# A change to a kernel

A Trainium2 kernel in raw Bass. Each change is traced through the code before it is run; then its result is given, and at the end why.

## The inputs

From the reference program:

~~~python
kernel_name = 'mk_adaln_ffn_d2_seqx_r4_f29fa9'
~~~

The reference program's inputs, by name, type and shape:

~~~text
x: float32 [8, 256, 1024]
condB_thresholds: float32 [8]
condB_deltas: float32 [8]
condB_zeropoints: float32 [8]
itok_B_0_2: int32 [8]
L0_ffn_router_w: float32 [4, 1024]
L0_ffn_A: float32 [4, 16, 1024]
L0_ffn_B: float32 [4, 1024, 16]
L1_cond_W: float32 [1024, 1024]
L1_cond_lora_A: float32 [5, 1024, 32]
L1_cond_lora_B_w: float32 [1024, 32]
L1_ffn_gate: float32 [8, 16]
L1_ffn_kernel: float32 [1024, 1024]
L1_ffn_bias: float32 [1024]
L1_ffn_lora_A: float32 [16, 32, 1024]
L1_ffn_lora_B: float32 [16, 1024, 32]
L1_ffn_lora_A_shared: float32 [32, 1024]
L1_ffn_lora_B_shared: float32 [1024, 32]
~~~

## The kernel

This version passes the check below. Parts that the changes do not touch are left out, as marked.

~~~python
import numpy as np
import concourse.bass as bass
from concourse import mybir
F32 = mybir.dt.float32
F32R = mybir.dt.float32r
I16 = mybir.dt.int16
I32 = mybir.dt.int32
U8 = mybir.dt.uint8
ALU = mybir.AluOpType
ACT = mybir.ActivationFunctionType
AX = mybir.AxisListType.X
P = 128
BATCH = 8
TOK = 256
TT = TOK // P
D = 1024
KT = D // P
G = 8
E, R0 = 4, 16
ER = E * R0
RT = ER + E
R = 32
NL = 16
RG = P // NL
NG = R // RG
LAB = 5
HALF = D // 2
HALVES = 2
STEPS = HALVES * KT
BG = P // R
LEVELS = 63.0
TOP_K = 2.0
ZSLOTS = 4
KPARTS = 4
WARM, WARMUPS = 256, 7
LORA0 = 4.0
LORA1 = 0.5
def build(nc, a, out_t, itok):
    arena = [(nc.sbuf_base + 31) // 32 * 32]
    def place(name, shape, dt, at=None, after=0):
        size = int(np.prod(shape[1:])) * mybir.dt.size(dt)
        size = (size + 31) // 32 * 32
        if at is None:
            at = arena[0]
            arena[0] += size
        t = nc.alloc_sbuf_tensor_at(name, shape, dt, offset=at + after)
        return t[:], at
# ... lines 48 to 81 left out
    before, _ = place("before", [P, TT, E, E], F32)
# ... lines 83 to 111 left out
    bu, _ = place("bu", [P, 2, 2 * R], F32)
    ubp, ubp_at = place("ubp", [P, KT, 2, 2 * R], F32R)
    bwp, _ = place("bwp", [P, KT * 2 * R + R], F32R, ubp_at)
    bwp_k = bwp[:, 0:KT * 2 * R].rearrange("p (k c) -> p k c", k=KT)
    cbd, _ = place("cbd", [P, BATCH // BG, P], F32, zt_at, TOK * 4)
    bdmask, _ = place("bdmask", [P, P], F32, zt_at, P * 4)
    betp, _ = place("betp", [P, KT, 2 * ER], F32R, bet_at)
    assert arena[0] <= nc.sbuf_usable_end, (arena[0], nc.sbuf_usable_end)
    t_dram = nc.dram_tensor("t_dram", (R, BATCH, D), F32).ap()
    u_dram = nc.dram_tensor("u_dram", (BATCH, P, KT, R), F32).ap()
    bank = [nc.alloc_psum_tensor(f"bank{i}", [P, HALF], F32)[:] for i in range(8)]
    obank, sbank, cols = bank[0:4], bank[4:6], bank[0:5]
    zbank, midbank, zsum = bank[6], bank[7], bank[5]
    vbank, cbank = [midbank, zbank], midbank
    kfirst = [obank[0], obank[1], obank[2], obank[3], sbank[1], zbank]
    tbank = [midbank, zbank]
    ubank = [(obank[3] if i == 1 else sbank[0])[:, 0:BATCH * R] for i in range(KT)]
    kbank = [kfirst + [obank[1], obank[2]], [zbank if o == KT - 2 else sbank[1] for o in range(KT)]]
    mgbank = midbank[:, HALF // 2:HALF]
    sem = nc.alloc_semaphore
    bdmask_in, ident_in, before_in, ab_in, bw_in, itok_in, alt_in, ra_in = (
        sem(n) for n in ("bdmask_in", "ident_in", "before_in", "ab_in", "bw_in", "itok_in", "alt_in", "ra_in"))
    lb_in = [sem(f"lb_in{g}") for g in range(NG)]
    xq_in = [sem("xq_in0"), sem("xq_in1")]
    k2_in, w_in, bet_in = sem("k2_in"), [sem("w_in0"), sem("w_in1")], sem("bet_in")
    bias_in, x_done, filled, last_stored = sem("bias_in"), sem("x_done"), sem("filled"), sem("last_stored")
    ones_made, bias_hi_made, bias_made, taken = sem("ones_made"), sem("bias_hi_made"), sem("bias_made"), sem("taken")
    lora_in = [sem(f"lora_in{g}") for g in range(NG)]
    small_in, warm_made = sem("small_in"), sem("warm_made")
    k_part_in = [sem(f"k_part_in{i}") for i in range(KPARTS)]
# ... lines 142 to 154 left out
    vfull, v_lo_made, v_made, v_copied = sem("vfull"), sem("v_lo_made"), sem("v_made"), sem("v_copied")
    bwp_padded, bwp_hi_made, bwp_made = sem("bwp_padded"), sem("bwp_hi_made"), sem("bwp_made")
    t_made = sem("t_made")
    kfull, k_sum, kp_hi_made, kp_lo_made = sem("kfull"), sem("k_sum"), sem("kp_hi_made"), sem("kp_lo_made")
# ... lines 159 to 168 left out
    bet_hi_made, bet_lo_made, bpfull, bp_made = sem("bet_hi_made"), sem("bet_lo_made"), sem("bpfull"), sem("bp_made")
    bp_lo_made, bp_copied = sem("bp_lo_made"), sem("bp_copied")
    mg_zeroed = sem("mg_zeroed")
    bufull, bu_made, bu_step, bu_summed = sem("bufull"), sem("bu_made"), sem("bu_step"), sem("bu_summed")
    zfull, zt_made = sem("zfull"), sem("zt_made")
    ub_hi_made, ub_lo_made, z_copied, eye_made = sem("ub_hi_made"), sem("ub_lo_made"), sem("z_copied"), sem("eye_made")
    XPARTS = 2
    XK = KT // XPARTS
    RING = len(obank)
    CRING = len(cols)
    TILES = TT * HALVES
    OWN = BATCH * TILES - HALVES
    ZADD = 1
    AHEAD, HOLD = 2, 2
    LAGS = [(3, 4, 6, 7, 9, 10), (3, 4, 5, 5, 5, 6), (2, 4, 4, 6, 7, 8), (2, 3, 3, 4, 4, 6), (2, 4, 5, 6, 7, 8), (2, 3, 4, 5, 6, 8), (1, 2, 2, 4, 5, 6), (2, 2, 2, 2, 4, 5)]
    TAKEN = [0, 1, 1, 2, 2, 2, 1, 1, 0, 1, 1, 1, 1, 1, 1, 1, 1, 2]
    ORDER = [(c, g) for c in range(BATCH) for g in range(G)]
    SLOTS = STEPS + BATCH * KT
    LAST = STEPS + BATCH * KT - 8
    rest, room = len(ORDER) - AHEAD - sum(TAKEN), LAST + 1 - len(TAKEN)
    TAKEN += [(i + 1) * rest // room - i * rest // room for i in range(room)]
    TAKEN += [0] * (SLOTS - len(TAKEN))
    starts = [AHEAD + sum(TAKEN[:i]) for i in range(SLOTS + 1)]
    GROUPS = [ORDER[starts[i]:starts[i + 1]] for i in range(SLOTS)] + [[]]
    DONE = [max([-1] + [i for i in range(SLOTS) if (c, G - 1) in GROUPS[i]]) for c in range(BATCH)]
    MID, RANK, EXP, GATE, TURN, OUT = {}, {}, {}, {}, {}, {}
    for c, d in enumerate(DONE):
        mid_at, rank_at, exp_at, gate_at, turn_at, out_at = LAGS[c]
        MID[d + mid_at], RANK[d + rank_at], EXP[d + exp_at], GATE[d + gate_at], TURN[d + turn_at] = c, c, c, c, c
        OUT[d + out_at if c < ZSLOTS else max(d + out_at, STEPS + (c - ZSLOTS + 1) * KT)] = c
    OUT = {c: at for at, c in OUT.items()}
    OUT_AT = OUT
    OUT = {at: c for c, at in OUT_AT.items()}
    XAT, UHAT, ULAT, BUAT, ZAT, ZLAT = (0, 1), 2, 3, 4, 5, 7
    V_AT = (4, 10)
    AB_PARTS = [(0, slice(0, D)), (1, slice(0, HALF)), (1, slice(HALF, D))]
    LOADS = STEPS - 2
    TLAG = 3
    def step_of(m):
        return m if m < KT else m + 2
    def load_of(n):
        return n if n < KT else 2 * KT - 1 - n if n < KT + 2 else n - 2
    def tile_of(n):
        return n if n < KT else STEPS - 1 - n
    def side(n):
        return n % 2 if n < KT else (n + 1) % 2
    def former(m):
        return {KT: KT - 1, KT + 1: KT - 2}.get(m, m - 2)
    ZEND = [max(b * KT, OUT_AT[b] - STEPS, 4) for b in range(BATCH)]
    CLOSE = [max(b * KT + 1, ZEND[b] + HOLD) for b in range(BATCH)]
    LAG = 3
    TAKE = [max(2 * q + 1, CLOSE[q // TILES]) + LAG for q in range(BATCH * TILES)]
    READ = [0, 0] + [DONE[c - 2] + 2 for c in range(2, BATCH)]
    STORE = [TAKE[(i + 1) * HALVES - 1] + 1 for i in range(BATCH * TT - 1)]
    FILLS = (2, 3)
    def slot(b, j):
        return STEPS + b * KT + j
    HOMES = [[0, 1, 2, 3]]
# ... lines 227 to 229 left out
    def acc(c):
        return HOMES[c][0]
    def turn(c, g):
        return HOMES[c][0 if g == 0 else 1 + (g - 1) % 3]
    def group(g):
        return slice(G - 1 - g, G - g)
    x_v, w_v, k_v = a["xt"], a["w"], a["k"]
    KO = KT // KPARTS
    with nc.allow_non_contiguous_dma(reason="rows of 1 KB and small constants"), nc.Block() as block:
        @block.gpsimd
        def _(pool):
            def quant_input(c):
                if c == 1:
                    pool.wait_ge(w_in[0], 16 * 2)
                if c >= 2:
                    pool.wait_ge(levels_made, (c - 1) * G)
                    pool.wait_ge(abs_made, c - 1)
                pool.dma_start(xq[:, c % 2], x_v[c]).then_inc(xq_in[c % 2], 16)
            def fill(b):
                rows = a["bias"][0:1].to_broadcast([TT * P, D])
                pool.dma_start(out_t[b].rearrange("t p d -> (t p) d"), rows).then_inc(filled, 16)
            def add_tile(b, t):
                pool.wait_ge(filled, 16 * BATCH)
                pool.wait_ge(taken, b * TILES + (t + 1) * HALVES)
                pool.dma_start(out_t[b, t], ost[:, t], accum_op=ALU.add).then_inc(out_stored[t], 16)
            def x_round(c):
                if c == 1:
                    pool.wait_ge(ofull, STEPS)
                elif c == 2:
                    pool.wait_ge(x_lo_made, XPARTS)
                else:
                    pool.wait_ge(x_done, c - 2)
                pool.dma_start(x_hi[c % 3], x_v[c]).then_inc(x_hi_in[c % 2], 16)
            def x_rest(c, p):
                part = slice(p * XK, (p + 1) * XK)
                pool.wait_ge(x_neg_made, (c - 1) * XPARTS + p + 1)
                pool.dma_start(x_lo[:, c % 2, part], x_v[c][:, part], accum_op=ALU.add).then_inc(x_lo_in, 16)
            for c in range(1, BATCH):
                if READ[c] < STEPS:
# ... lines 269 to 287 left out
        def _(sp):
# ... lines 289 to 310 left out
            def table_rows(g):
                sp.wait_ge(t_made, HALVES * (g + 1))
                at = g // 2 * 2 * R
                sp.dma_start(t_dram[g * RG:(g + 1) * RG].rearrange("r b d -> (r b) d"), tst[at:at + 2 * R, g % 2]).then_inc(t_stored[g], 16)
            def adapters(b):
                s = b % 2
                sp.dma_start(ub[:, s, :, 0:R], u_dram[b]).then_inc(ub_in[s], 16)
                sp.dma_start(ub[:, s, :, R:2 * R], a["al"][bass.ds(label[b], 1)].rearrange("o p k r -> p (o k) r")).then_inc(ub_in[s], 16)
            def rows(b):
                sp.dma_start(tb[0:R, b % 2], t_dram[:, b]).then_inc(tb_in[b % 2], 16)
            def u_store(i):
                sp.wait_ge(u_made, i + 1)
                sp.dma_start(u_dram[:, :, i].rearrange("b p r -> p b r"), ust[:, i % 2].rearrange("p (b r) -> p b r", b=BATCH)).then_inc(u_stored[i % 2], 16)
# ... lines 324 to 371 left out
        def _(act):
            def magnitude(c):
                if c:
                    act.wait_ge(masked, c * (G - 1))
                nc.scalar.activation(absx, xq[:, c % 2], ACT.Abs).then_inc(abs_made, 1)
            def levels(c, g):
                if g == 0 and c == 0:
                    act.wait_ge(x_first_in, 16)
                elif g == 0:
                    act.wait_ge(xq_in[c % 2], 16 * ((c + 1) // 2))
                if c * G + g >= 2:
                    act.wait_ge(raised, c * G + g - 1)
                nc.scalar.activation(level[:, g % 2], xq[:, c % 2], ACT.Copy, scale=inv[:, group(g)]).then_inc(levels_made, 1)
            def raise_levels(c, g):
                act.wait_ge(levels_made, c * G + g + 1)
                if g == 3 and c == 0:
                    act.wait_ge(ab_lo_made, len(AB_PARTS))
                if g == 3 and c:
                    act.wait_ge(mid_made, c)
                elif g >= 4:
                    act.wait_ge(merged, c * (G - 1) + g - 3)
                elif c and g < 3:
                    act.wait_ge(merged, c * (G - 1) + g - 2)
                nc.scalar.activation(val[:, turn(c, g)], level[:, g % 2], ACT.Relu, bias=shift[:, group(g)],
                                     scale=par[:, 1, group(g)]).then_inc(raised, 1)
            def quant(c, g):
                if g + 1 < G:
                    levels(c, g + 1)
                elif c + 1 < BATCH:
                    levels(c + 1, 0)
                raise_levels(c, g)
                if c and g == 0:
                    magnitude(c)
            def weight_hi(m):
                n = step_of(m)
                act.wait_ge(w_in[side(n)], 16 * (m // 2 + 1))
                if n >= 2:
                    act.wait_ge(ofull, n - 1)
                nc.scalar.activation(w_hi[side(n)], wst[side(n)], ACT.Copy).then_inc(w_hi_made, 1)
            def kp_split(h):
                for o in range(KT):
                    act.wait_ge(k_sum, h * KT + o + 1)
                    if h == 1 and o < KT - 1:
                        act.wait_ge(kp_read, o + 1)
                    elif h == 1:
                        act.wait_ge(ofull, KT)
                    if h == 1:
                        act.wait_ge(vfull, 1)
                    nc.scalar.activation(kp_hi[:, o], kst[:, o], ACT.Copy).then_inc(kp_hi_made, 1)
            def v_lo_rows(h):
                act.wait_ge(vfull, h + 1)
                for g in range(2):
                    act.wait_ge(t_stored[g], 16)
                nc.scalar.activation(tb[R:2 * R, 0, h * HALF:(h + 1) * HALF], vbank[h][0:R], ACT.Copy, scale=LORA1).then_inc(v_lo_made, 1)
            def v_copy():
                act.wait_ge(v_made, HALVES)
                nc.scalar.activation(tb[R:2 * R, 1], tb[R:2 * R, 0], ACT.Copy).then_inc(v_copied, 1)
            def bwp_hi():
                act.wait_ge(bw_in, 16)
                nc.scalar.activation(bwp_k[:, :, R:2 * R], bw[:, :, 0:R], ACT.Copy).then_inc(bwp_hi_made, 1)
            def gate_exp(c):
                act.wait_ge(gap_made, c + 1)
                nc.scalar.activation(expo, gap, ACT.Exp).then_inc(exp_made, 1)
            def gated_out(c):
                act.wait_ge(mgt_full, c + 1)
                if c >= ZSLOTS:
                    act.wait_ge(ofull, STEPS + (c - ZSLOTS + 1) * TILES)
                nc.scalar.activation(zt[2 * R:P, c % ZSLOTS], mgbank[ER:2 * ER, 0:TOK], ACT.Copy).then_inc(mgt_made, 1)
            def x_part(p):
                act.wait_ge(xs_in, 16)
                act.wait_ge(ofull, STEPS)
                part = slice(p * XK, (p + 1) * XK)
                nc.scalar.activation(x_hi[0][:, part], xs[:, part], ACT.Copy).then_inc(x_hi_made, 1)
            def x_neg(c, p):
                act.wait_ge(x_hi_in[c % 2], 16 * ((c + 1) // 2))
                if c == 1:
                    act.wait_ge(ofull, STEPS)
                else:
                    act.wait_ge(x_done, c - 1)
                part = slice(p * XK, (p + 1) * XK)
                nc.scalar.activation(x_lo[:, c % 2, part], x_hi[c % 3][:, part].bitcast(F32), ACT.Copy, scale=-1.0).then_inc(x_neg_made, 1)
            def ub_hi(c):
                act.wait_ge(ub_in[c % 2], 32 * (c // 2 + 1))
                if c:
                    act.wait_ge(z_read, c)
                    act.wait_ge(bufull, c)
                else:
                    act.wait_ge(vfull, HALVES)
                nc.scalar.activation(ubp[:, :, 0], ub[:, c % 2], ACT.Copy).then_inc(ub_hi_made, 1)
            def z_copy(c):
                act.wait_ge(z_read, c + 1)
                if c >= ZSLOTS:
                    act.wait_ge(ofull, STEPS + (c - ZSLOTS + 1) * TILES)
                nc.scalar.activation(zt[0:2 * R, c % ZSLOTS], zbank[2 * R:P, 0:TOK], ACT.Copy).then_inc(z_copied, 1)
                if c:
                    act.wait_ge(zt_made, c)
                else:
                    act.wait_ge(bias_made, 1)
                nc.scalar.activation(zs, zbank[0:2 * R, 0:TOK], ACT.Copy).then_inc(z_copied, 1)
            def eyes():
                act.wait_ge(ident_made, 1)
                for i in range(2):
                    last = nc.scalar.activation(bu[0:2 * R, i], ident[0:2 * R, 0:2 * R].bitcast(F32), ACT.Copy)
                last.then_inc(eye_made, 1)
            def bu_out(c):
                act.wait_ge(bufull, c + 1)
                if c >= 2:
                    act.wait_ge(zfull, c - 1)
                nc.scalar.activation(bu[2 * R:P, c % 2], zsum[0:ER, TOK:TOK + 2 * R], ACT.Copy).then_inc(bu_made, 1)
            def bp_lo_out():
                for h in range(HALVES):
                    act.wait_ge(bpfull, h + 1)
                    for g in range(2, NG):
                        act.wait_ge(t_stored[g], 16)
                    nc.scalar.activation(tb[2 * R:P, 0, h * HALF:(h + 1) * HALF], sbank[h][0:ER], ACT.Copy).then_inc(bp_lo_made, 1)
            def bp_copy():
                act.wait_ge(bp_made, HALVES)
                nc.scalar.activation(tb[2 * R:P, 1], tb[2 * R:P, 0], ACT.Copy).then_inc(bp_copied, 1)
            def bias_hi():
                act.wait_ge(bias_in, 16)
                nc.scalar.activation(bias, bias_raw, ACT.Copy).then_inc(bias_hi_made, 1)
            def out_tile(n):
                c, (t, h) = n // TILES, divmod(n % TILES, HALVES)
                act.wait_ge(ofull, STEPS + n + 1)
                if c:
                    act.wait_ge(out_stored[t], 16 * c)
                nc.scalar.activation(ost[:, t, h * HALF:(h + 1) * HALF], cols[n % CRING], ACT.Copy).then_inc(taken, 1)
            def rows_out(n):
                g, h = divmod(n, HALVES)
                act.wait_ge(tfull, n + 1)
                at = g // 2 * 2 * R
                nc.scalar.activation(tst[at:at + 2 * R, g % 2, h * HALF:(h + 1) * HALF], tbank[g % 2][h * 2 * R:(h + 1) * 2 * R],
                                     ACT.Copy).then_inc(t_made, 1)
            for m in range(KT // 4):
                act.wait_ge(afull, m + 1)
# ... lines 507 to 512 left out
            for part in AB_PARTS:
                nc.scalar.activation(ab[(slice(None),) + part], ab_raw[(slice(None),) + part], ACT.Copy).then_inc(ab_hi_made, 1)
            weight_hi(0)
            kp_split(0)
            bwp_hi()
            act.wait_ge(ident_in, 16)
            nc.scalar.activation(ident, ident_raw, ACT.Copy).then_inc(ident_made, 1)
            def u_out(n):
                act.wait_ge(ufull, n + 1)
                if n >= 2:
                    act.wait_ge(u_stored[n % 2], 16 * (n // 2))
                nc.scalar.activation(ust[:, n % 2], ubank[n], ACT.Copy).then_inc(u_made, 1)
            act.wait_ge(tables, 1)
            def p_out(n):
                act.wait_ge(ofull, n + 1)
                h, i = n // KT, tile_of(n)
                nc.scalar.activation(p_hi[:, h, i], obank[n % RING], ACT.Copy).then_inc(p_hi_made, 1)
            levels(0, 0)
            raise_levels(0, 0)
            act.wait_ge(bwp_made, 1)
            weight_hi(1)
            u_out(0)
            p_out(0)
            for i in range(HALVES):
                rows_out(i)
            magnitude(0)
            levels(0, 1)
            u_out(1)
            raise_levels(0, 1)
            weight_hi(2)
            levels(0, 2)
            for n in range(STEPS):
                if n > 1 and n + 1 < STEPS and n + 1 not in (KT, KT + 1):
                    weight_hi(load_of(n + 1))
                if n == KT:
                    u_out(n - 1)
                if n > 1:
                    p_out(n - 1)
                if 1 < n <= NG:
                    for i in range(HALVES):
                        rows_out((n - 1) * HALVES + i)
# ... lines 554 to 559 left out
                if n == STEPS - 1:
                    act.wait_ge(ofull, STEPS - 1)
                    act.wait_ge(bet_in, 16)
                    nc.scalar.activation(betp[:, :, ER:2 * ER], bet[:, :, ER:2 * ER], ACT.Copy).then_inc(bet_hi_made, 1)
                if n in OUT:
                    gated_out(OUT[n])
# ... lines 566 to 572 left out
                for c, g in GROUPS[n + 1]:
                    quant(c, g)
                if n in EXP:
                    gate_exp(EXP[n])
            p_out(STEPS - 1)
            for p in range(XPARTS):
                x_part(p)
            ub_hi(0)
            for c, g in GROUPS[STEPS + 1]:
                quant(c, g)
            bp_lo_out()
            eyes()
            for q in range(BATCH * KT + LAG + 1):
                b, j = divmod(q, KT)
                if q == 2:
                    z_copy(0)
                if b + 1 < BATCH and j == ZLAT:
                    z_copy(b + 1)
                if q == 2:
                    bp_copy()
                if q == 3:
                    bu_out(0)
                for n in range(BATCH * TILES):
                    if TAKE[n] == q:
                        out_tile(n)
                if slot(b, j) in OUT:
                    gated_out(OUT[slot(b, j)])
                if 0 < q < BATCH * KT:
                    for c, g in GROUPS[slot(b, j) + 1]:
                        quant(c, g)
                if slot(b, j) in EXP:
                    gate_exp(EXP[slot(b, j)])
                if b + 1 < BATCH and j in XAT:
                    x_neg(b + 1, XAT.index(j))
                if b + 1 < BATCH and j == UHAT:
                    ub_hi(b + 1)
                if b + 1 < BATCH and j == BUAT:
# ... lines 610 to 614 left out
        def _(dve):
            def value(c, g):
                dve.wait_ge(raised, c * G + g + 1)
                v = val[:, turn(c, g)]
                nc.vector.tensor_scalar(v, v, width[:, group(g)], unshift[:, group(g)], ALU.min, ALU.add).then_inc(valued, 1)
            def mask(c, g):
                if g == 1:
                    if c:
                        dve.wait_ge(merged, c * (G - 1))
                elif g >= 3:
                    dve.wait_ge(merged, c * (G - 1) + g - 2)
                nc.vector.tensor_scalar(inside[:, g % 2], absx, thr[:, group(g)], None, ALU.is_gt).then_inc(masked, 1)
            def merge(c, g):
                dve.wait_ge(valued, c * G + g + 1)
                dve.wait_ge(masked, c * (G - 1) + g)
                if g == 1:
                    dve.wait_ge(begun, c + 1)
                else:
                    dve.wait_ge(merged, c * (G - 1) + g - 1)
                nc.vector.copy_predicated(val[:, acc(c)], inside[:, g % 2], val[:, turn(c, g)]).then_inc(merged, 1)
            def begin(c):
                dve.wait_ge(valued, c * G + 1)
                dve.wait_ge(abs_made, c + 1)
                nc.vector.scalar_tensor_tensor(val[:, acc(c)], absx, thr[:, group(0)], val[:, acc(c)],
                                               ALU.is_gt, ALU.mult).then_inc(begun, 1)
            def quant(c, g):
                value(c, g)
                if g == 0:
                    begin(c)
                if g + 1 < G:
                    mask(c, g + 1)
                if g:
                    merge(c, g)
            def weight_lo(m):
                n = step_of(m)
                dve.wait_ge(w_hi_made, m + 1)
                if n >= 2:
                    dve.wait_ge(ofull, n - 1)
                nc.vector.tensor_tensor(w_lo[side(n)], wst[side(n)], w_hi[side(n)].bitcast(F32), ALU.subtract).then_inc(w_lo_made, 1)
            def v_add(h):
                dve.wait_ge(v_lo_made, h + 1)
                row = tb[R:2 * R, 0, h * HALF:(h + 1) * HALF]
                nc.vector.scalar_tensor_tensor(row, vbank[h][R:2 * R], LORA1, row, ALU.mult, ALU.add).then_inc(v_made, 1)
            def bp_add(h):
                dve.wait_ge(bp_lo_made, h + 1)
                at = slice(h * HALF, (h + 1) * HALF)
                nc.vector.tensor_tensor(tb[2 * R:P, 0, at], sbank[h][ER:2 * ER], tb[2 * R:P, 0, at], ALU.add).then_inc(bp_made, 1)
            def k_add(h, o):
                if h:
                    dve.wait_ge(k2_in, 16)
                else:
                    dve.wait_ge(k_part_in[o // KO], 16)
                dve.wait_ge(kfull, h * KT + o + 1)
                nc.vector.tensor_tensor(kst[:, o], kbank[h][o], kst[:, o], ALU.add).then_inc(k_sum, 1)
            def kp_lo_part(h):
                if h:
                    dve.wait_ge(vfull, 1)
                for o in range(KT):
                    dve.wait_ge(kp_hi_made, h * KT + o + 1)
                    nc.vector.tensor_tensor(kp_lo[:, o], kst[:, o], kp_hi[:, o].bitcast(F32), ALU.subtract).then_inc(kp_lo_made, 1)
# ... lines 675 to 684 left out
            nc.vector.tensor_tensor(gmix, gate_rep.unsqueeze(1).to_broadcast([P, RG, BATCH]),
                                    gsel.unsqueeze(2).to_broadcast([P, RG, BATCH]), ALU.mult).then_inc(gmix_made, 1)
            nc.vector.memset(mg[:, :, 0:ER], 0.0).then_inc(mg_zeroed, 1)
            GATE_STEPS = 10
            def then(ins, n):
                ins.then_inc(gate_step, 1)
                dve.wait_ge(gate_step, n)
            def order(c):
                n = c * GATE_STEPS
                mid = midbank[:, 0:TT * RT].rearrange("p (t m) -> p t m", t=TT)
                dve.wait_ge(mid_made, c + 1)
                dve.wait_ge(before_in, 16)
                logits = mid[:, :, ER:RT]
                mine = lg.unsqueeze(3).to_broadcast([P, TT, E, E])
                other = lg.unsqueeze(2).to_broadcast([P, TT, E, E])
                nc.vector.tensor_copy(lg, logits).then_inc(gate_step, 1)
                nc.vector.reduce_max(best, logits, AX).then_inc(gate_step, 1)
                dve.wait_ge(gate_step, n + 1)
                nc.vector.tensor_tensor(ties, other, mine, ALU.is_equal).then_inc(gate_step, 1)
                nc.vector.tensor_tensor(beats, other, mine, ALU.is_gt).then_inc(gate_step, 1)
                dve.wait_ge(gate_step, n + 2)
                nc.vector.tensor_tensor(gap, lg, best.unsqueeze(2).to_broadcast([P, TT, E]), ALU.subtract).then_inc(gap_made, 1)
                dve.wait_ge(gate_step, n + 3)
                nc.vector.tensor_tensor(ties, ties, before, ALU.mult).then_inc(gate_step, 1)
                dve.wait_ge(gate_step, n + 5)
                nc.vector.tensor_tensor(beats, beats, ties, ALU.add).then_inc(gate_step, 1)
                dve.wait_ge(gate_step, n + 6)
                nc.vector.reduce_sum(rank, beats, AX).then_inc(gate_step, 1)
# ... lines 713 to 725 left out
            def x_part(p):
                dve.wait_ge(x_hi_made, p + 1)
                part = slice(p * XK, (p + 1) * XK)
                nc.vector.tensor_tensor(x_lo[:, 0, part], xs[:, part], x_hi[0][:, part].bitcast(F32),
                                        ALU.subtract).then_inc(x_lo_made, 1)
            def ub_lo(c):
                dve.wait_ge(ub_hi_made, c + 1)
                nc.vector.tensor_tensor(ubp[:, :, 1], ub[:, c % 2], ubp[:, :, 0].bitcast(F32), ALU.subtract).then_inc(ub_lo_made, 1)
            for m in range(KT // 4, KT // 2):
                dve.wait_ge(afull, m + 1)
# ... lines 736 to 740 left out
            def ab_lo(n):
                dve.wait_ge(ab_hi_made, n + 1)
                at = (slice(2 * R, 3 * R) if n else slice(R, 2 * R),) + AB_PARTS[n]
                nc.vector.tensor_tensor(ab[at], ab_raw[at], ab[at].bitcast(F32), ALU.subtract).then_inc(ab_lo_made, 1)
# ... lines 745 to 753 left out
                last = nc.vector.scalar_tensor_tensor(cbd[:, q], cbank[:, q * P:(q + 1) * P], LORA1, bdmask, ALU.mult, ALU.mult)
            last.then_inc(cbd_made, 1)
            ab_lo(2)
            dve.wait_ge(bwp_hi_made, 1)
            nc.vector.tensor_tensor(bwp_k[:, :, 0:R], bw[:, :, 0:R], bwp_k[:, :, R:2 * R].bitcast(F32), ALU.subtract).then_inc(bwp_made, 1)
            value(0, 0)
            weight_lo(1)
            begin(0)
            mask(0, 1)
            quant(0, 1)
            def ranks(k):
                if k in RANK:
                    order(RANK[k])
                if k in GATE:
                    gate(GATE[k])
            def p_out(n):
                dve.wait_ge(p_hi_made, n + 1)
                h, i = n // KT, tile_of(n)
                if n < KT:
                    dve.wait_ge(tfull, n // HALVES * HALVES + HALVES)
                nc.vector.tensor_tensor(p_lo[:, h, i], obank[n % RING], p_hi[:, h, i].bitcast(F32), ALU.subtract).then_inc(ofree, 1)
            for n in range(STEPS):
                if 1 < n < KT:
                    k_add(1, n - 2)
                if n == KT:
                    k_add(1, KT - 1)
                    kp_lo_part(1)
                if n and n + 1 < STEPS and n + 1 not in (KT, KT + 1):
                    weight_lo(load_of(n + 1))
                if n:
                    p_out(n - 1)
                if n - 1 in V_AT:
                    v_add(V_AT.index(n - 1))
                if n == STEPS - 1:
                    dve.wait_ge(bet_hi_made, 1)
                    nc.vector.tensor_tensor(betp[:, :, 0:ER], bet[:, :, 0:ER], betp[:, :, ER:2 * ER].bitcast(F32), ALU.subtract).then_inc(bet_lo_made, 1)
                if n == KT - 1:
                    k_add(1, n - 1)
                for c, g in GROUPS[n]:
                    quant(c, g)
                ranks(n)
            p_out(STEPS - 1)
            for p in range(XPARTS):
                x_part(p)
            ub_lo(0)
            dve.wait_ge(bias_hi_made, 1)
            nc.vector.tensor_tensor(bias[R:2 * R], bias_raw[R:2 * R], bias[R:2 * R].bitcast(F32),
                                    ALU.subtract).then_inc(bias_made, 1)
            def bu_add(c):
                dve.wait_ge(bu_made, c + 1)
                row = bu[2 * R:P, c % 2]
                nc.vector.tensor_tensor(row, zsum[ER:2 * ER, TOK:TOK + 2 * R], row, ALU.add).then_inc(bu_step, 1)
                dve.wait_ge(bu_step, c + 1)
                nc.vector.tensor_tensor(row, zsum[ER:2 * ER, TOK + 2 * R:TOK + 4 * R], row, ALU.add).then_inc(bu_summed, 1)
            def z_sum(c):
                dve.wait_ge(zfull, c + 1)
                dve.wait_ge(z_copied, 2 * (c + 1))
                nc.vector.tensor_tensor(zt[0:2 * R, c % ZSLOTS], zsum[0:2 * R, 0:TOK], zs, ALU.add).then_inc(zt_made, 1)
            for b in range(BATCH):
                for j in range(KT):
                    if b * KT + j - ZADD in ZEND:
                        z_sum(ZEND.index(b * KT + j - ZADD))
                    if b == 0 and j == 4:
                        bu_add(0)
                    if b + 1 < BATCH and j == BUAT + 1:
                        bu_add(b + 1)
                    ranks(slot(b, j))
                    for c, g in GROUPS[slot(b, j)]:
                        quant(c, g)
                    if b == 0 and j == 0:
                        for h in range(HALVES):
                            bp_add(h)
                    if b + 1 < BATCH and j == ULAT:
                        ub_lo(b + 1)
        @block.tensor
        def _(pe):
            mm = nc.tensor.matmul
            gm = gmix.rearrange("p r b -> p (r b)")
            def keep_warm(n):
                for _ in range(n):
                    mm(obank[3][:, 0:WARM], warm[:, 0:P], warm, start=True, stop=True)
            pe.wait_ge(warm_made, 1)
            keep_warm(WARMUPS)
            pe.wait_ge(gmix_made, 1)
            def k_update(h, o):
                if h == 0 and o >= len(kfirst):
                    pe.wait_ge(k_sum, o - len(kfirst) + 2)
                elif h and o == 0:
                    pe.wait_ge(ab_lo_made, len(AB_PARTS))
                    pe.wait_ge(k_sum, KT)
                elif h and o == KT - 1:
                    pe.wait_ge(k_sum, KT + o - 1)
                elif h and o < KT - 2:
                    pe.wait_ge(k_sum, KT + o)
                elif h:
                    pe.wait_ge(t_made, HALVES * NG)
                mm(kbank[h][o], ab[:, 0, o * P:(o + 1) * P], ab[:, 1, h * HALF:(h + 1) * HALF],
                   start=True, stop=True).then_inc(kfull, 1)
            def v_product(h):
                pe.wait_ge(bwp_padded, 1)
                pe.wait_ge(t_made, NG * HALVES)
                pe.wait_ge(bwp_made, 1)
                pe.wait_ge(kp_lo_made, (h + 1) * KT)
                for o in range(KT):
                    mm(vbank[h][0:3 * R], bwp[:, 2 * R * o:2 * R * o + 3 * R], kp_hi[:, o], start=o == 0, stop=False)
                    last = mm(vbank[h][0:3 * R], bwp[:, 2 * R * o:2 * R * o + 3 * R], kp_lo[:, o], start=False, stop=o == KT - 1)
                last.then_inc(vfull, 1)
            for g in range(NG):
                pe.wait_ge(lora_in[g], 16)
                for o in range(KT):
# ... lines 864 to 875 left out
            def u_product(n):
                pe.wait_ge(w_in[n % 2], 16 * (n // 2 + 1))
                if n >= 2:
                    pe.wait_ge(u_made, n)
                for o in range(KT):
                    if n == 0 and o == 2:
                        pe.wait_ge(ab_lo_made, 2)
                        for k in range(len(kfirst)):
                            k_update(0, k)
                    mm(ubank[n], wst[n % 2][:, o], aefft[:, o], start=o == 0, stop=False)
            def u_adapters(n):
                pe.wait_ge(alt_in, 16 * BATCH)
                pe.wait_ge(cbd_made, 1)
                for q in range(BATCH // BG):
                    last = mm(ubank[n][:, q * P:(q + 1) * P], alt[:, q, n * P:(n + 1) * P], cbd[:, q],
                              start=False, stop=q == BATCH // BG - 1)
                last.then_inc(ufull, 1)
            def table_product(n):
                g, h = divmod(n, HALVES)
                pe.wait_ge(lb_in[g], 16)
                if g == 0:
                    pe.wait_ge(cbd_made, 1)
                elif g == 1:
                    pe.wait_ge(k_sum, KT)
                else:
                    pe.wait_ge(t_made, HALVES * (g - 1))
                mm(tbank[g % 2][h * 2 * R:(h + 1) * 2 * R], gm, lb[:, g, h * HALF:(h + 1) * HALF], start=True, stop=True).then_inc(tfull, 1)
            def mid(c):
                pe.wait_ge(merged, (c + 1) * (G - 1))
                pe.wait_ge(ra_in, 16)
                if c:
                    pe.wait_ge(mgt_made, c)
                else:
                    pe.wait_ge(v_made, 1)
                for t in range(TT):
                    for k in range(KT):
                        last = mm(midbank[:, t * RT:(t + 1) * RT], val[:, acc(c), k, t * P:(t + 1) * P], ra[:, k],
                                  start=k == 0, stop=k == KT - 1)
                last.then_inc(mid_made, 1)
            def gated_turn(c):
                pe.wait_ge(mg_made, c + 1)
                if c == 0:
                    pe.wait_ge(mg_zeroed, 1)
                for t in range(TT):
                    last = mm(mgbank[:, t * P:(t + 1) * P], mg[:, t], ident.bitcast(F32), start=True, stop=True)
                last.then_inc(mgt_full, 1)
            def bu_begin(c):
                pe.wait_ge(ub_lo_made, c + 1)
                if c:
                    pe.wait_ge(zt_made, c)
                    pe.wait_ge(bu_summed, c)
                else:
                    pe.wait_ge(bp_made, HALVES)
                for k in range(KT):
                    last = mm(zsum[:, TOK:TOK + 4 * R], betp[:, k], ubp[:, k].rearrange("p h c -> p (h c)"), start=k == 0, stop=k == KT - 1)
                last.then_inc(bufull, 1)
            def z_begin(c):
                t = c % 2
                if c:
                    pe.wait_ge(z_copied, 2 * c)
                pe.wait_ge(ub_lo_made, c + 1)
                if c:
                    pe.wait_ge(x_hi_in[c % 2], 16 * ((c + 1) // 2))
                    pe.wait_ge(x_lo_in, 16 * c * XPARTS)
                else:
                    pe.wait_ge(x_lo_made, XPARTS)
                for k in range(KT):
                    both = ubp[:, k].rearrange("p h c -> p (h c)")
                    mm(zbank[:, 0:TOK], both, x_hi[c % 3][:, k], start=k == 0, stop=False)
                    last = mm(zbank[:, 0:TOK], both, x_lo[:, t, k], start=False, stop=k == KT - 1)
                last.then_inc(z_read, 1)
            def z_end(c):
                pe.wait_ge(eye_made, 1)
                pe.wait_ge(bu_summed, c + 1)
                pe.wait_ge(z_copied, 2 * c + 1)
                pe.wait_ge(mgt_made, c + 1)
                if c:
                    pe.wait_ge(zt_made, c)
                else:
                    pe.wait_ge(bp_made, HALVES)
                mm(zsum[0:2 * R, 0:TOK], bu[:, c % 2], zt[:, c % ZSLOTS], start=True, stop=True).then_inc(zfull, 1)
            def first_tile():
                pe.wait_ge(w_lo_made, 1)
# ... lines 959 to 962 left out
                for o in range(KT):
# ... lines 964 to 967 left out
                    pe.wait_ge(kp_lo_made, o + 1)
                    last = mm(obank[0], w_hi[0][:, o], kp_lo[:, o], start=False, stop=o == KT - 1)
                last.then_inc(ofull, 1)
            for n in range(STEPS):
                h, i = n // KT, tile_of(n)
                if n < KT - 1:
                    if n != 1:
                        u_product(n)
                    if n:
                        u_adapters(n)
                    else:
                        for k in range(len(kfirst), KT):
                            k_update(0, k)
                if n == KT - 1:
                    k_update(1, n - 1)
                if h == 0 and n in MID:
                    mid(MID[n])
                if n == 0:
                    first_tile()
                else:
                    pe.wait_ge(w_lo_made, load_of(n) + 1)
                    if n >= RING:
                        pe.wait_ge(ofree, n - RING + 1)
                    for o in range(KT):
                        if n == KT:
                            pe.wait_ge(kp_lo_made, h * KT + o + 1)
                        mm(obank[n % RING], w_hi[side(n)][:, o], kp_hi[:, o], start=o == 0, stop=False)
                        mm(obank[n % RING], w_hi[side(n)][:, o], kp_lo[:, o], start=False, stop=False)
                        if o == KT - 2 and i * P // HALF == h:
                            pe.wait_ge(ident_made, 1)
                            mm(obank[n % RING][:, i * P % HALF:i * P % HALF + P], ident, ident, start=False, stop=False)
                        last = mm(obank[n % RING], w_lo[side(n)][:, o], kp_hi[:, o], start=False, stop=o == KT - 1)
                        if n == KT - 1 and o < KT - 1:
                            last.then_inc(kp_read, 1)
                        if n == KT - 1 and o == KT - 2:
                            k_update(1, n)
                    last.then_inc(ofull, 1)
                if n == 0:
                    u_adapters(0)
                if n < NG:
                    for i in range(HALVES):
                        table_product(n * HALVES + i)
                if n == KT - 1:
                    u_product(n)
                    u_adapters(n)
                if 0 < n < KT - 1:
                    k_update(1, n - 1)
                if n in V_AT:
                    v_product(V_AT.index(n))
                if n in MID and h:
                    mid(MID[n])
                if n in TURN:
                    gated_turn(TURN[n])
            pe.wait_ge(bet_lo_made, 1)
            pe.wait_ge(k_sum, HALVES * KT)
            for h in range(HALVES):
                for o in range(KT):
                    k = tile_of(h * KT + o)
                    pe.wait_ge(ofree, h * KT + o + 1)
                    mm(sbank[h], betp[:, k], p_hi[:, h, k], start=o == 0, stop=False)
                    last = mm(sbank[h], betp[:, k], p_lo[:, h, k], start=False, stop=o == KT - 1)
                last.then_inc(bpfull, 1)
            def close(n):
                c, (t, h) = n // TILES, divmod(n % TILES, HALVES)
                mm(cols[n % CRING], zt[:, c % ZSLOTS, t * P:(t + 1) * P], tb[:, c % 2, h * HALF:(h + 1) * HALF],
                   start=False, stop=True).then_inc(ofull, 1)
            for q in range(BATCH * KT):
# ... lines 1035 to 1042 left out
                if part == 0:
                    if n < RING:
                        pe.wait_ge(ofree, STEPS)
                    elif n < CRING:
                        pe.wait_ge(bp_made, HALVES)
                    else:
                        pe.wait_ge(taken, n - CRING + 1)
# ... lines 1050 to 1052 left out
                        pe.wait_ge(ones_made, 1)
                        pe.wait_ge(bias_made, 1)
                    mm(o, ones, bias[:, h * HALF:(h + 1) * HALF], start=True, stop=False)
                for k in range(part * KT // 2, (part + 1) * KT // 2):
                    mm(o, x_hi[b % 3][:, k, at], p_hi[:, h, k], start=k == 0 and n < OWN, stop=False)
                    mm(o, x_hi[b % 3][:, k, at], p_lo[:, h, k], start=False, stop=False)
                    last = mm(o, x_lo[:, s, k, at], p_hi[:, h, k], start=False, stop=False)
                if j == KT - 1:
                    last.then_inc(x_done, 1)
                if q == 1:
                    z_begin(0)
                if q == 2:
                    bu_begin(0)
                if q in ZEND:
                    z_end(ZEND.index(q))
                if q in CLOSE:
                    c = CLOSE.index(q)
                    pe.wait_ge(zt_made, c + 1)
                    pe.wait_ge(tb_in[c % 2], 16 * (c // 2 + 1))
                    pe.wait_ge(v_made, HALVES)
                    pe.wait_ge(v_copied, 1)
                    pe.wait_ge(bp_made, HALVES)
                    if c:
                        pe.wait_ge(bp_copied, 1)
# ... lines 1077 to 1088 left out
def kernel(**inputs):
# ... lines 1090 to 1094 left out
    before = np.broadcast_to((i4[None, :] < i4[:, None]).astype(np.float32), (P, TT, E, E))
    arrays = {
        "xt": c(v["x"].reshape(BATCH, TOK, KT, P).transpose(0, 3, 2, 1)),
        "small": c(np.concatenate([
            np.broadcast_to(np.concatenate([v["condB_thresholds"], v["condB_deltas"], v["condB_zeropoints"]]), (P, 3 * G)),
            np.tile(v["L1_ffn_gate"].T, (RG, 1)), (i16[:, None] // NL == np.arange(RG)[None, :]).astype(np.float32)], axis=1)),
        "ra": c(np.concatenate([v["L0_ffn_A"].reshape(ER, D), v["L0_ffn_router_w"]]).reshape(RT, KT, P).transpose(2, 1, 0)),
        "bet": c(np.tile(v["L0_ffn_B"].reshape(E, KT, P, R0).transpose(2, 1, 0, 3).reshape(P, KT, ER), (1, 1, 2))),
        "w": c(v["L1_cond_W"].reshape(KT, P, KT, P).transpose(2, 1, 0, 3)),
        "k": c(v["L1_ffn_kernel"].reshape(KT, P, HALVES, HALF).transpose(2, 1, 0, 3)),
        "ab": c(np.tile(np.stack([v["L1_ffn_lora_A_shared"], v["L1_ffn_lora_B_shared"].T], 1), (3, 1, 1))),
        "la": c(v["L1_ffn_lora_A"].transpose(1, 0, 2).reshape(NG, P, D).transpose(1, 0, 2)),
        "lb": c(v["L1_ffn_lora_B"].transpose(2, 0, 1).reshape(NG, P, D).transpose(1, 0, 2)),
        "bw": c(np.tile(v["L1_cond_lora_B_w"].reshape(KT, P, R).transpose(1, 0, 2), (1, 1, BG))),
# ... lines 1109 to 1117 left out
    aps = {k: nc.dram_tensor(f"{k}_in", x.shape, mybir.dt.from_np(x.dtype), kind="ExternalInput").ap() for k, x in arrays.items()}
    out_t = nc.dram_tensor("out_t", (BATCH, TT, P, D), F32, kind="ExternalOutput").ap()
# ... lines 1120 to 1124 left out
~~~

## The check

Each version is built for the chip and then run in the instruction-level simulator with its race detector on. The run must end, and the outputs must be finite and agree with the reference within bounds. A version can fail by a data race, a semaphore race, a deadlock, NaN or inf, wrong values, a read of memory that it has not written, or a refusal by the build. The simulator fills memory that was never written with NaN and refuses most reads of bytes that still belong to an earlier tile.

## Change 1, to the kernel above

~~~diff
--- before.py
+++ after.py
@@ -126,7 +126,7 @@
     kfirst = [obank[0], obank[1], obank[2], obank[3], sbank[1], zbank]
     tbank = [midbank, zbank]
     ubank = [(obank[3] if i == 1 else sbank[0])[:, 0:BATCH * R] for i in range(KT)]
-    kbank = [kfirst + [obank[1], obank[2]], [zbank if o == KT - 2 else sbank[1] for o in range(KT)]]
+    kbank = [kfirst + [obank[1], obank[2]], [zbank if o in (4, 6) else sbank[1] for o in range(KT)]]
     mgbank = midbank[:, HALF // 2:HALF]
     sem = nc.alloc_semaphore
     bdmask_in, ident_in, before_in, ab_in, bw_in, itok_in, alt_in, ra_in = (
@@ -180,11 +180,11 @@
     OWN = BATCH * TILES - HALVES
     ZADD = 1
     AHEAD, HOLD = 2, 2
-    LAGS = [(3, 4, 6, 7, 9, 10), (3, 4, 5, 5, 5, 6), (2, 4, 4, 6, 7, 8), (2, 3, 3, 4, 4, 6), (2, 4, 5, 6, 7, 8), (2, 3, 4, 5, 6, 8), (1, 2, 2, 4, 5, 6), (2, 2, 2, 2, 4, 5)]
-    TAKEN = [0, 1, 1, 2, 2, 2, 1, 1, 0, 1, 1, 1, 1, 1, 1, 1, 1, 2]
+    LAGS = [(3, 3, 6, 7, 8, 9), (3, 3, 3, 4, 4, 6), (2, 4, 4, 6, 7, 9), (2, 3, 3, 4, 5, 6), (3, 6, 6, 7, 8, 9), (2, 3, 4, 5, 5, 7), (1, 2, 2, 4, 5, 6), (2, 2, 2, 3, 4, 5)]
+    TAKEN = [1, 0, 1, 2, 2, 1, 1, 1, 1, 1, 1, 1, 1, 1, 1, 1, 1, 2]
     ORDER = [(c, g) for c in range(BATCH) for g in range(G)]
     SLOTS = STEPS + BATCH * KT
-    LAST = STEPS + BATCH * KT - 8
+    LAST = STEPS + BATCH * KT - 9
     rest, room = len(ORDER) - AHEAD - sum(TAKEN), LAST + 1 - len(TAKEN)
     TAKEN += [(i + 1) * rest // room - i * rest // room for i in range(room)]
     TAKEN += [0] * (SLOTS - len(TAKEN))
@@ -199,8 +199,9 @@
     OUT = {c: at for at, c in OUT.items()}
     OUT_AT = OUT
     OUT = {at: c for c, at in OUT_AT.items()}
-    XAT, UHAT, ULAT, BUAT, ZAT, ZLAT = (0, 1), 2, 3, 4, 5, 7
+    XAT, UHAT, ULAT, BUAT, ZAT, ZLAT = (0, 2), 3, 3, 3, 5, 7
     V_AT = (4, 10)
+    K_AT = {1: (0,), 2: (1,), 3: (2,), 4: (3, 4), 5: (5, 6), 6: (7,)}
     AB_PARTS = [(0, slice(0, D)), (1, slice(0, HALF)), (1, slice(HALF, D))]
     LOADS = STEPS - 2
     TLAG = 3
@@ -529,13 +530,13 @@
                 nc.scalar.activation(p_hi[:, h, i], obank[n % RING], ACT.Copy).then_inc(p_hi_made, 1)
             levels(0, 0)
             raise_levels(0, 0)
+            magnitude(0)
             act.wait_ge(bwp_made, 1)
             weight_hi(1)
             u_out(0)
             p_out(0)
             for i in range(HALVES):
                 rows_out(i)
-            magnitude(0)
             levels(0, 1)
             u_out(1)
             raise_levels(0, 1)
@@ -760,7 +761,10 @@
             weight_lo(1)
             begin(0)
             mask(0, 1)
-            quant(0, 1)
+            value(0, 1)
+            mask(0, 2)
+            weight_lo(2)
+            merge(0, 1)
             def ranks(k):
                 if k in RANK:
                     order(RANK[k])
@@ -773,12 +777,11 @@
                     dve.wait_ge(tfull, n // HALVES * HALVES + HALVES)
                 nc.vector.tensor_tensor(p_lo[:, h, i], obank[n % RING], p_hi[:, h, i].bitcast(F32), ALU.subtract).then_inc(ofree, 1)
             for n in range(STEPS):
-                if 1 < n < KT:
-                    k_add(1, n - 2)
+                for o in K_AT.get(n - 1, ()):
+                    k_add(1, o)
                 if n == KT:
-                    k_add(1, KT - 1)
                     kp_lo_part(1)
-                if n and n + 1 < STEPS and n + 1 not in (KT, KT + 1):
+                if n > 1 and n + 1 < STEPS and n + 1 not in (KT, KT + 1):
                     weight_lo(load_of(n + 1))
                 if n:
                     p_out(n - 1)
@@ -787,8 +790,6 @@
                 if n == STEPS - 1:
                     dve.wait_ge(bet_hi_made, 1)
                     nc.vector.tensor_tensor(betp[:, :, 0:ER], bet[:, :, 0:ER], betp[:, :, ER:2 * ER].bitcast(F32), ALU.subtract).then_inc(bet_lo_made, 1)
-                if n == KT - 1:
-                    k_add(1, n - 1)
                 for c, g in GROUPS[n]:
                     quant(c, g)
                 ranks(n)
@@ -841,12 +842,10 @@
                 elif h and o == 0:
                     pe.wait_ge(ab_lo_made, len(AB_PARTS))
                     pe.wait_ge(k_sum, KT)
-                elif h and o == KT - 1:
-                    pe.wait_ge(k_sum, KT + o - 1)
-                elif h and o < KT - 2:
-                    pe.wait_ge(k_sum, KT + o)
+                elif h and o == 4:
+                    pe.wait_ge(t_made, HALVES * NG)
                 elif h:
-                    pe.wait_ge(t_made, HALVES * NG)
+                    pe.wait_ge(k_sum, KT + (o if o < 4 else o - 1))
                 mm(kbank[h][o], ab[:, 0, o * P:(o + 1) * P], ab[:, 1, h * HALF:(h + 1) * HALF],
                    start=True, stop=True).then_inc(kfull, 1)
             def v_product(h):
@@ -978,8 +977,6 @@
                     else:
                         for k in range(len(kfirst), KT):
                             k_update(0, k)
-                if n == KT - 1:
-                    k_update(1, n - 1)
                 if h == 0 and n in MID:
                     mid(MID[n])
                 if n == 0:
@@ -999,8 +996,6 @@
                         last = mm(obank[n % RING], w_lo[side(n)][:, o], kp_hi[:, o], start=False, stop=o == KT - 1)
                         if n == KT - 1 and o < KT - 1:
                             last.then_inc(kp_read, 1)
-                        if n == KT - 1 and o == KT - 2:
-                            k_update(1, n)
                     last.then_inc(ofull, 1)
                 if n == 0:
                     u_adapters(0)
@@ -1010,8 +1005,8 @@
                 if n == KT - 1:
                     u_product(n)
                     u_adapters(n)
-                if 0 < n < KT - 1:
-                    k_update(1, n - 1)
+                for o in K_AT.get(n, ()):
+                    k_update(1, o)
                 if n in V_AT:
                     v_product(V_AT.index(n))
                 if n in MID and h:
~~~

### Trace

1. The hunks, in the diff's order.
 - `kbank[1]`: `o` = 4 and 6 go to `zbank` (bank 6), the others to `sbank[1]` (bank 5).
 - `LAGS`, `TAKEN`, `LAST`: the schedule of quantisation groups, `MID`, `RANK`, `EXP`, `GATE`, `TURN`, `OUT`, and so `ZEND`, `CLOSE`, `TAKE`.
 - `XAT` (0,1) to (0,2), `UHAT` 2 to 3, `ULAT` stays 3, `BUAT` 4 to 3; new `K_AT`.
 - ACT: `magnitude(0)` moves up, ahead of the `bwp_made` wait.
 - DVE prologue: `quant(0, 1)` is spelled out with `weight_lo(2)` inside; the loop's `weight_lo` starts at n = 2; `k_add(1, o)` follows `K_AT`.
 - PE: the waits in `k_update(1, o)`, and the calls placed by `K_AT`.

2. Banks of the second k half. PE issues o = 0, 1, 2 at n = 1, 2, 3, then 3 and 4 at n = 4, 5 and 6 at n = 5, 7 at n = 6. The chain on bank 5 is 0, 1, 2, 3, 5, 7. The wait is `k_sum, KT + (o if o < 4 else o - 1)`. For o = 3 it is 11, reached by `k_add(1, 2)`. For o = 5 it is 12, reached by `k_add(1, 3)`. For o = 7 it is 14, reached by `k_add(1, 5)`. Each names the add that read the bank last.

3. Bank 6 carries o = 4, then 6. For o = 4 the wait is `t_made, HALVES * NG` = 8, so ACT's `rows_out(6)` and `rows_out(7)`, the last readers of `tbank[1]`, are done. For o = 6 it is 13, reached by `k_add(1, 4)`. The later `v_product(1)` waits `kp_lo_made` 16, which needs every `k_sum`. The banks hold.

4. Can these waits cross? DVE adds 0, 1, 2 at n = 2, 3, 4, then 3 and 4 at n = 5, 5 and 6 at n = 6, 7 at n = 7, first in the iteration. PE at n = 5 needs `w_lo_made` 6, given by DVE at n = 4; its `k_update(1, 5)` needs `k_add(1, 3)` at DVE n = 5, whose `kfull` 12 came from PE n = 4. `t_made` 8 comes in ACT's iteration 4, which needs `ofull` 4 and `tfull` 8, both from PE n = 3. No cycle here.

5. DVE prologue: `weight_lo(2)` waits `w_hi_made` 3 and `ofull` 1. ACT reaches `weight_hi(2)` after `u_out(0)`, `p_out(0)`, `rows_out`, `u_out(1)` and `raise_levels(0, 1)`, none of which waits on DVE work placed after `mask(0, 2)`. The loop then begins at `load_of(3)` = 3, so the count of `w_lo_made` stays in order.

6. `magnitude(0)` reads `xq[:, 0]` after `levels(0, 0)` waited `x_first_in` on the same queue. Where `absx` lies is in left-out lines, so an alias cannot be decided.

7. Group schedule. The explicit `TAKEN` now sums to 20 over 18 slots, so `rest` = 42 and `room` = 54. `GROUPS[0]` = [(0, 2)], formerly empty. DVE runs `GROUPS[n]` from n = 0. The printed ACT loop runs `GROUPS[n + 1]`, hence from 1. Whether ACT does (0, 2) in lines 554 to 559 or 566 to 572 is not shown. Without it `levels(0, 4)` would wait for `raised` 3 for ever, but this stays open.

8. `DONE` comes to 4, 12, 20, 30, 41, 51, 61, 71. With `LAGS`, `MID` is at 7, 15, 22, 32, 44, 53, 62, 73, and `OUT_AT` is 13, 18, 29, 36, 50, 58, 67, 76. Each `mid(c + 1)` falls after `OUT_AT[c]`, and ACT's `raise_levels(c, 3)` comes no earlier than the slot of `mid(c - 1)` on PE (ACT slots 7 and 15 for c = 1, 2). `RANK[c + 1]` lies beyond `GATE[c]` throughout. These lags order properly.

9. `ZEND[b] = max(b * KT, OUT_AT[b] - STEPS, 4)` gives 4, 8, 16, 24, 34, 42, 51, 60. `CLOSE` is 6, 10, 18, 26, 36, 44, 53, 62. The largest `TAKE` is 66, inside `range(BATCH * KT + LAG + 1)`, which ends at 67. Tile 21 opens at q = 42 and needs tile 16, taken at 39. The ring suffices.

10. `BUAT` = 3. On DVE the last loop tests `j == BUAT + 1`, now j = 4, and calls `bu_add(b + 1)`. For b = 0 that is `bu_add(1)` in slot j = 4, right after `bu_add(0)`. It begins with `dve.wait_ge(bu_made, c + 1)`, so `bu_made` must reach 2.

11. Who supplies that? `bu_made` rises only in ACT's `bu_out(c)`, one per call, and `bu_out(1)` waits `bufull` 2. The second `bufull` comes from PE's `bu_begin(1)`, which has `pe.wait_ge(zt_made, c)` with c = 1. `zt_made` is raised by `z_sum(0)` on DVE.

12. Where is `z_sum(0)`? The line is `if b * KT + j - ZADD in ZEND`, with `ZADD` = 1 and `ZEND[0]` = 4, so it is issued at b = 0, j = 5. At j = 4 the test value is 3, which is not in `ZEND`. DVE therefore stands at `bu_add(1)` in j = 4 while the `z_sum(0)` it needs lies behind it in the same stream.

 Before the change `BUAT + 1` was 5, and in slot j = 5 `z_sum(0)` was issued ahead of `bu_add(1)`; the cycle is new.

13. Can something break it? The Trainium skill's PSUM page calls VectorE's queue strict FIFO, so `z_sum(0)` cannot pass a blocked wait. The cycle is DVE `bu_add(1)`, ACT `bu_out(1)`, PE `bu_begin(1)`, DVE `z_sum(0)`. It holds wherever the left-out lines put `bu_begin(1)` on PE or `bu_out(1)` on ACT, since the `zt_made` wait is inside `bu_begin`. If PE calls it at j = 3, PE also blocks before `z_end(0)` at q = 4, which adds a second knot.

14. The remaining constants: with `UHAT` = 3, ACT's `ub_hi(1)` waits `z_read` 1 and `bufull` 1, from PE's q = 1 and q = 2. `ULAT` = 3 places `ub_lo(1)` after it. `x_neg` at j = 0 and 2 keeps its part order. These close.

15. Weighing: the bank and `k_sum` changes are sound, and `GROUPS[0]` on ACT is undecided but would also hang. The DVE cycle in slot j = 4 of batch 0 is certain on every schedule, and no earlier fault was found on the printed lines. The forecast is a deadlock at `bu_add(1)`, with `bu_made` left at 1.

Verdict before the run: it deadlocks (chance of passing: 4 in 100).

### Result

The version deadlocked.

~~~text
DeadlockException: Deadlock detected!
simulate(): machine quiescent with 10 timeline(s) still parked — deadlock:
  Core 0: PE waits for DVE, DVE waits for ACT, ACT waits for PE.
  Core 0: PE is stuck at I-3176 (EventSemaphore, just before kernel.py:929): zt_made (Sem216) is 0 and must be >= 1. DVE I-1768 (TensorTensor, kernel.py:812) would add 1, but comes 6 instructions after I-1757, where DVE is stuck; 7 more instructions would add to it.
  Core 0: DVE is stuck at I-1757 (TensorTensor, kernel.py:806): bu_made (Sem212) is 1 and must be >= 2. ACT I-871 (Activation, kernel.py:481) would add 1, but ACT is stuck at it; 6 more instructions would add to it.
  Core 0: ACT is stuck at I-871 (Activation, kernel.py:481): bufull (Sem211) is 1 and must be >= 2. PE I-3184 (Matmult, kernel.py:929) would add 1, but comes 8 instructions after I-3176, where PE is stuck; 6 more instructions would add to it.
  Core 0: PL is stuck at I-148 (DMACopy, kernel.py:263): x_done (Sem119) is 0 and must be >= 1. PE I-3287 (Matmult, kernel.py:1054) would add 1, but comes 99 instructions after I-3176, where PE is stuck; 7 more instructions would add to it.
  Core 0: SP is stuck at I-473 (DMACopy, kernel.py:321): ofull (Sem1
~~~

## Trying a fix

Steps 10 to 13 found it: PE waits `zt_made` 1 in `bu_begin(1)`, ACT waits `bufull` 2 and DVE waits `bu_made` 2, six instructions before `z_sum(0)`. `BUAT` = 3 is the fault; 4 restores the slot after `z_sum(0)`, and `ZEND[0]` cannot drop below 4 with `bu_add(0)` at j = 4.

~~~diff
--- before.py
+++ after.py
@@ -200,5 +200,5 @@
     OUT_AT = OUT
     OUT = {at: c for c, at in OUT_AT.items()}
-    XAT, UHAT, ULAT, BUAT, ZAT, ZLAT = (0, 2), 3, 3, 3, 5, 7
+    XAT, UHAT, ULAT, BUAT, ZAT, ZLAT = (0, 2), 3, 3, 4, 5, 7
     V_AT = (4, 10)
     K_AT = {1: (0,), 2: (1,), 3: (2,), 4: (3, 4), 5: (5, 6), 6: (7,)}
~~~

With `BUAT` = 4, DVE issues `z_sum(0)` in slot j = 5 ahead of `bu_add(1)`, and PE likely calls `bu_begin(1)` at q = 4 after `z_end(0)`. Later `ZEND` values fall at j = 0 to 3 wherever another batch follows, so they precede it too. The other new constants stay and their printed waits close. The risk is a later fault in left-out lines or in the tail schedule, which the stalled run never reached; a pass is more likely than not. Chance of passing: 82 in 100.

The patched version passed the check.

The run confirms that `BUAT` = 4 cures the deadlock with all other hunks in place, each untested alone; it was not run on a chip. The patch gives up the change's earlier `BUAT` slot in every batch. Since `ZEND` is later than j = 3 only in batch 0 among those with a successor, a delay for `bu_add(1)` and its partners alone would likely do, but the calls of `bu_begin(b + 1)` on PE and `bu_out(b + 1)` on ACT are left out. The forecast's `bu_begin(1)` at q = 4 is a guess at left-out lines.

## Why change 1 failed

The rule comes from the code and the message: a wait cannot be met by an increment that stands behind it on the same stream, nor by one that depends on such an increment through other engines. Before the change `BUAT + 1` was 5, the slot in which DVE issues `z_sum(0)` first, and that order protected these lines. The Trainium skill's page on debugging hangs names unsatisfiable semaphore waits as a cause, so a chip would hang too (not run).

The trace in hindsight. The forecast of a deadlock at `bu_add(1)` was right. Steps 10 to 12 decided it and hold. Recounted, `DONE` 4, 12, 20, 30, 41, 51, 61, 71 and the `ZEND` and `CLOSE` figures hold.

The doubt in step 7 about `GROUPS[0]` on ACT rested on left-out lines. The patched version keeps that schedule and passes, so it does not hang there, and the words "would also hang" in step 15 are false. The layout behind `absx` in step 6 is still not printed, but the pass with `magnitude(0)` moved shows no race. The second knot in step 13, `z_end(0)` behind the blocked PE, is likely, but the message does not name it. Step 9's opening of tile 21 at q = 42 leans on lines not printed; the run passed with that ring.

To carry over. When a slot constant moves one engine's step earlier, list what that step waits for through the other engines, and check that no link is an increment issued later on the same stream; here `BUAT + 1` against `ZEND[0] + ZADD`.
